# A change to a kernel

A Trainium2 kernel in raw Bass. Each change is traced through the code before it is run; then its result is given, and at the end why.

## The inputs

The reference program's inputs, by name, type and shape:

~~~text
x: float32 [3125, 128]
src: int32 [53125]
dst: int32 [53125]
edge_attr_32: float32 [53125, 32]
L0_gnn_Wq: float32 [128, 128]
L0_gnn_bq: float32 [128]
L0_gnn_Wk: float32 [128, 128]
L0_gnn_bk: float32 [128]
L0_gnn_Wv: float32 [128, 128]
L0_gnn_bv: float32 [128]
L0_gnn_We: float32 [32, 8]
L0_gnn_be: float32 [8]
L0_gnn_Wo: float32 [128, 128]
L0_gnn_bo: float32 [128]
L1_gnn_W: float32 [128, 128]
L1_gnn_b: float32 [128]
~~~

## The kernel

This version passes the check below. Parts that the changes do not touch are left out, as marked.

~~~python
from contextlib import ExitStack
import numpy as np
import concourse.bass as bass
from concourse import mybir
F32 = mybir.dt.float32
BF16 = mybir.dt.bfloat16
F16 = mybir.dt.float16
I32 = mybir.dt.int32
ALU = mybir.AluOpType
ACT = mybir.ActivationFunctionType
AX_X = mybir.AxisListType.X
P = 128
N = 3125
NT = 25
NPAD = NT * P
E = 53125
T = 13
GE = P * T
GROUPS = -(-E // GE)
H = 8
DH = 16
D = 128
EF = 32
C = H * (DH + 1)
HT = H * T
BIG = -1.0e30
EPS_LN = 1e-5
ATANH_MAX = 1.0 - 1e-5
SERIES_BELOW = 0.125
HI, LO = 50, 64
PCH = 5
CH = [(0, 4), (4, 8), (8, 12), (12, 13)]
NCH = len(CH)
TA = CH[2][1]
TB = CH[2][0]
class Steps:
    def __init__(self, nc, eng, sem, base):
        self.nc, self.eng, self.sem, self.base, self.k = nc, eng, sem, base, 0
    def mark(self, ins):
        self.k += 1
        ins.then_inc(self.sem, 1)
    def sync(self):
        self.eng.wait_ge(self.sem, self.base + self.k)
    def then(self, ins):
        self.mark(ins)
        self.eng.wait_ge(self.sem, self.base + self.k)
    def check(self, total):
        assert self.k == total, (self.k, total)
def wait_apart(eng, sem, value, passed):
    if not isinstance(value, int):
        value = eng.to_reg(value)
    eng.wait_ge(*passed)
    eng.wait_ge(sem, value)
NA = 11
NB = 5
N1 = 15
DG = GROUPS // 2
W = 32
ROW0 = [min(max(round((t + 0.5) * P * N / E - W / 2), 0), P - W) for t in range(T)]
BANKS = [(0, 4), (4, 8), (8, 12), (12, 16), (16, 20), (20, 24), (24, NT)]
HALVES = [(0, 4), (4, 7)]
ROUND = 12582912.0
SC = H + C + 1
TILES = GROUPS * T
DQ = 104
NE = 14
NN = 2
NE1 = 1
NN1 = 13
def rsqrt(link, y, v, t, meanwhile=None):
    nc_v = link.nc.vector
    def then(ins):
        link.mark(ins)
        if meanwhile:
            meanwhile()
        link.sync()
    then(nc_v.tensor_scalar(y.bitcast(I32), v.bitcast(I32), 1, None, ALU.logical_shift_right))
    then(nc_v.tensor_scalar(y.bitcast(I32), y.bitcast(I32), -1.0, float(0x5F3759DF), ALU.mult, ALU.add))
    for _ in range(3):
        then(nc_v.tensor_tensor(t, y, y, ALU.mult))
        then(nc_v.scalar_tensor_tensor(out=t, in0=t, scalar=-0.5, in1=v, op0=ALU.mult, op1=ALU.mult))
        then(nc_v.scalar_tensor_tensor(out=y, in0=t, scalar=1.5, in1=y, op0=ALU.add, op1=ALU.mult))
def build(nc, x, src_t, dst_t, dst_before, dst_after, dst_first, dst_run, src_run, attr, wqkv, bqkv, we, be, wo, bo, w1t, b1,
          ident_in, iota_in, imj_in, out):
    q_tab = nc.dram_tensor("q_tab", (NPAD, D), F32, kind="Internal").ap()
    kv_tab = nc.dram_tensor("kv_tab", (NPAD, 2 * D), F32, kind="Internal").ap()
    x2_tab = nc.dram_tensor("x2_tab", (NPAD, D + 1), F32, kind="Internal").ap()
    hs_tab = nc.dram_tensor("hs_tab", (NPAD, D), F32, kind="Internal").ap()
    dinv_tab = nc.dram_tensor("dinv_tab", (NPAD, 1), F32, kind="Internal").ap()
    od_tab = nc.dram_tensor("od_tab", (NPAD, 1), F32, kind="Internal").ap()
    state_tab = nc.dram_tensor("state_tab", (NPAD, SC), F32, kind="Internal").ap()
    sum_tab = nc.dram_tensor("sum_tab", (NPAD, D), F32, kind="Internal").ap()
    line_tab = nc.dram_tensor("line_tab", (2 * GROUPS, P), BF16, kind="Internal").ap()
    dloc_tab = nc.dram_tensor("dloc_tab", (TILES, P), BF16, kind="Internal").ap()
    with ExitStack() as ctx:
        def sb(name, shape, dt=F32):
            return ctx.enter_context(nc.sbuf_tensor(name, shape, dt))
        def pb(name, shape, dt=F32):
            return ctx.enter_context(nc.psum_tensor(name, shape, dt))
        def sem(name):
            return ctx.enter_context(nc.semaphore(name))
# ... lines 102 to 159 left out
        S = sb("S", [P, 2, T, P])
        ST = sb("ST", [P, 2, T, P])
# ... lines 162 to 177 left out
        R = sb("R", [P, 2, C + 1])
# ... lines 179 to 202 left out
        def place(tile, at, n=DG * T):
            return tile[:, at * DG * T:at * DG * T + n]
        def runs(words):
            return words.rearrange("p (g t) -> p g t", g=DG)
        early = S[:, 1].rearrange("p t e -> p (t e)")
        dst_run_i = runs(place(early, 1)).bitcast(I32)
# ... lines 209 to 216 left out
        def oh_key(t):
            at = t % 7 * NT * W
            return oh_keys[t // 7][:, at:at + NT * W]
        oh_node = wv[:].rearrange("p t c -> p (t c)").bitcast(BF16)[:, 0:T * P].rearrange("p (t k) -> p t k", t=T)
        counts = xt[:, :, 0:D]
# ... lines 222 to 279 left out
        s_qkv = sem("s_qkv")
        s_tab = [sem(f"s_tab{i}") for i in range(2)]
        s_oh = sem("s_oh")
        s_hist = sem("s_hist")
# ... lines 284 to 287 left out
        s_xwin = [sem(f"s_xwin{i}") for i in range(2)]
        s_kv = [[sem(f"s_kv{i}_{c}") for c in range(NCH)] for i in range(2)]
        s_S = sem("s_S")
        s_Sa = sem("s_Sa")
# ... lines 292 to 294 left out
        s_st = sem("s_st")
        s_qt = sem("s_qt")
        s_prod = sem("s_prod")
        s_bias = sem("s_bias")
        s_sc = sem("s_sc")
        s_v1 = sem("s_v1")
        s_v1T = sem("s_v1T")
        s_cf = sem("s_cf")
        s_cfT = sem("s_cfT")
        s_v2 = sem("s_v2")
        s_v2T = sem("s_v2T")
        s_cb = sem("s_cb")
        s_cbT = sem("s_cbT")
        s_dfac = sem("s_dfac")
        s_fac = sem("s_fac")
        s_facd = sem("s_facd")
        s_z = sem("s_z")
        s_p = sem("s_p")
        s_wv = sem("s_wv")
        s_agg = sem("s_agg")
        s_rc = sem("s_rc")
        s_R = sem("s_R")
        s_agn = sem("s_agn")
        s_agTp = sem("s_agTp")
        s_agT = sem("s_agT")
        s_o = sem("s_o")
        s_x2 = sem("s_x2")
        s_x2st = sem("s_x2st")
        s_xn2 = sem("s_xn2")
        s_xn2T = sem("s_xn2T")
        s_h2T = sem("s_h2T")
        s_h1 = sem("s_h1")
        s_nc = sem("s_nc")
        s_ln = sem("s_ln")
        s_dinv = sem("s_dinv")
        s_b1d = sem("s_b1d")
        s_hs = sem("s_hs")
        s_hsst = sem("s_hsst")
        s_dA = sem("s_dA")
        s_dB = sem("s_dB")
        s_dM = sem("s_dM")
        s_pad = sem("s_pad")
        s_x2l = [sem(f"s_x2l{i}") for i in range(NT // PCH)]
        s_odl = sem("s_odl")
        s_dvst = sem("s_dvst")
        s_odw = sem("s_odw")
        s_faults = sem("s_faults")
        s_faultsT = sem("s_faultsT")
        s_orderly = sem("s_orderly")
        s_idx1 = sem("s_idx1")
        s_shift1 = sem("s_shift1")
        s_ohr = sem("s_ohr")
        s_cnt = sem("s_cnt")
        s_cntc = sem("s_cntc")
        s_xw1 = [sem(f"s_xw1{i}") for i in range(2)]
        s_g1 = [sem(f"s_g1{i}") for i in range(2)]
        s_S1 = sem("s_S1")
        s_agg1 = sem("s_agg1")
        s_R1 = sem("s_R1")
        s_ss1 = sem("s_ss1")
        s_zz1 = sem("s_zz1")
        s_norm1 = sem("s_norm1")
        s_th1 = sem("s_th1")
        s_y1 = sem("s_y1")
        s_yst = sem("s_yst")
        s_d1 = sem("s_d1")
        (s_e_blank, s_e_init, s_e_idx, s_e_attr, s_e_rep, s_e_repT, s_e_bias, s_e_sc, s_e_scT, s_e_z, s_e_exp, s_e_wv,
         s_e_sum, s_e_new, s_e_own) = (s_stp, s_st, s_qt, s_prod, s_bias, s_sc, s_v1, s_v1T, s_cf, s_cfT, s_v2, s_v2T,
                                       s_cb, s_cbT, s_dA)
        s_e_got = s_kv[0]
        s_e_put = s_attr
        (s_n_got, s_n_agn, s_n_agTp, s_n_agT, s_n_o, s_n_x2, s_n_put, s_n_own) = (
            s_xwin[0], s_agn, s_agTp, s_agT, s_o, s_x2, s_x2st, s_dB)
        (s_e_blank1, s_e_init1, s_e_idx1, s_e_put1, s_e_rep1, s_e_repT1, s_e_same1, s_e_sum1, s_e_new1, s_e_own1) = (
            s_dfac, s_fac, s_facd, s_z, s_p, s_wv, s_agg, s_agg1, s_rc, s_R)
        s_e_got1 = s_g1
        (s_n_got1, s_n_z1, s_n_ss1, s_n_norm1, s_n_th1, s_n_y1, s_n_put1, s_n_own1) = (
            s_xw1[0], s_zz1, s_ss1, s_norm1, s_th1, s_y1, s_yst, s_d1)
        block = ctx.enter_context(nc.Block())
        def node_rows(tab):
            return tab.rearrange("(p n) d -> p n d", n=NT)
        sum_banks = [ps_r, ps_q[0]]
        count_banks = [ps_q[0], ps_q[1], ps_s[0], ps_s[1], ps_b, ps_c, ps_f]
        turned = [ps_f, ps_c]
        def h1_of(i):
            bank = [ps_q[0], ps_q[1], ps_s[0], ps_s[1], ps_b, ps_r, turned[1]][i // 4]
            return bank[:, i % 4 * D:(i % 4 + 1) * D]
        def known(g):
            return isinstance(g, int)
        def orderly(eng, passed):
            wait_apart(eng, s_orderly, 1, passed)
            return eng.to_reg(eng.value_load(orderly_i[0:1, 0:1], min_val=0, max_val=1))
        @block.sync
        def _(sp):
            for c in range(NT // PCH):
                rows = slice(PCH * c, PCH * c + PCH)
                sp.dma_start(xt[:, rows, 0:D], node_rows(x)[:, rows, :]).then_inc(s_xin[c], 16)
            for dst, src in ((wqkv_s[:], wqkv), (bqkv_s[:], bqkv.partition_broadcast(P)), (ident[:], ident_in)):
                sp.dma_start(dst, src).then_inc(s_w, 16)
            for dst, src in ((iota[:], iota_in), (imj[:], imj_in),
                             (dst_i[:].rearrange("p g t -> p (g t)"), dst_t),
                             (src_i[:].rearrange("p g t -> p (g t)"), src_t),
                             (before_i[:], dst_before), (after_i[:], dst_after),
                             (first_i[:], dst_first.partition_broadcast(P)),
                             (dst_run_i, dst_run.rearrange("p (g t) -> p g t", g=DG)),
                             (src_run_i[:].rearrange("p g t -> p (g t)"), src_run),
                             (be_s[:], be), (wo_s[:], wo),
                             (bo_s[:], bo), (w1_s[:], w1t), (b1_s[:], b1.partition_broadcast(P))):
                sp.dma_start(dst, src).then_inc(s_in, 16)
            sp.wait_ge(s_pool0, 1)
            for k in range(4):
                sp.dma_start(we4[EF * k:EF * k + EF, H * k:H * k + H], we).then_inc(s_in, 16)
            for c in range(NT // PCH):
                sp.wait_ge(s_qkv, PCH * (c + 1))
                rows = slice(PCH * c, PCH * c + PCH)
                sp.dma_start(node_rows(q_tab)[:, rows, :], qkv[:, c % 2, :, 0:D]).then_inc(s_tab[c % 2], 16)
                sp.dma_start(node_rows(kv_tab)[:, rows, :], qkv[:, c % 2, :, D:3 * D]).then_inc(s_tab[c % 2], 16)
            sp.wait_ge(s_partrow, 2)
            sp.dma_start(line_tab, part_rows[:]).then_inc(s_line_st, 16)
            sp.wait_ge(s_line_st, 16)
            sp.dma_start(line[:], line_tab.partition_broadcast(H)).then_inc(s_line, 16)
            sp.wait_ge(s_dlocrow, 1)
            sp.dma_start(dloc_tab.rearrange("(c q) p -> q c p", q=DQ), dloc_rows[:]).then_inc(s_dloc_st, 16)
            sp.wait_ge(s_base, 1)
            sp.wait_ge(s_tab[0], 32 * 3)
            sp.wait_ge(s_tab[1], 32 * 2)
            sp.wait_ge(s_dloc_st, 16)
            def base_of(g):
                return sp.value_load(base_i[0:1, g:g + 1] if known(g) else base_i[0:1, bass.ds(g, 1)],
                                     min_val=0, max_val=N - P)
            def load_dloc(g, b):
                if not (known(g) and g < 2):
                    wait_apart(sp, s_st, g - 1, (s_base, 1))
                sp.dma_start(dloc_b[:, b, :], dloc_tab.rearrange("(g t) p -> g (t p)", t=T)[bass.ds(g, 1), :]
                             .partition_broadcast(P)).then_inc(s_dlocb[b], 16)
            def load_edges(g, b):
                if not (known(g) and g < 2):
                    wait_apart(sp, s_bias, g - 1, (s_base, 1))
                sp.dma_start(attr_s[:, b, 0:3, :],
                             attr[bass.ds(g, 1), 0:3 * P, :].rearrange("o (k p) e -> p (o k) e", p=P)).then_inc(s_attr[b], 16)
                sp.dma_start(attr_s[0:EF, b, 3, :],
                             attr[bass.ds(g, 1), 3 * P:T * EF, :].rearrange("o p e -> p (o e)")).then_inc(s_attr[b], 16)
                load_dloc(g, b)
                w = base_of(g)
                if not (known(g) and g < 2):
                    wait_apart(sp, s_qt, NCH * (g - 1), (s_base, 1))
                sp.dma_start(qwin[:, b, :], q_tab[bass.ds(w, P), :]).then_inc(s_qwin[b], 16)
            def load_nodes(g, b):
                w = base_of(g)
                if not (known(g) and g < 2):
                    wait_apart(sp, s_x2, 2 * g - 2, (s_base, 1))
                sp.dma_start(xwin[:, b, 0:D], x[bass.ds(w, P), :]).then_inc(s_xwin[b], 16)
            def store_nodes(g, b):
                w = base_of(g)
                wait_apart(sp, s_x2, 2 * g + 2, (s_base, 1))
                if not (known(g) and g == 0):
                    wait_apart(sp, s_x2st, 16 * g, (s_base, 1))
                sp.dma_start(x2_tab[bass.ds(w, P), :], x2[:, b, :]).then_inc(s_x2st, 16)
# ... lines 453 to 490 left out
                sp.dma_start(od_t[:], od_tab.rearrange("(p n) o -> p (n o)", n=NT)).then_inc(s_odl, 16)
            for c in range(NT // PCH):
                rows = slice(PCH * c, PCH * c + PCH)
                sp.dma_start(xt[:, rows, :], node_rows(x2_tab)[:, rows, :]).then_inc(s_x2l[c], 16)
            sp.wait_ge(s_dinv, 1)
            sp.dma_start(dinv_tab.rearrange("(p n) o -> p (n o)", n=NT), dinv_t[:]).then_inc(s_dvst, 16)
            for c in range(NT // PCH):
                rows = slice(PCH * c, PCH * c + PCH)
                sp.wait_ge(s_hs, PCH * (c + 1))
                sp.dma_start(node_rows(hs_tab)[:, rows, :], hs_t[:, rows, :]).then_inc(s_hsst, 16)
            sp.wait_ge(s_dvst, 16)
            def load_window(g, b):
                w = base_of(g)
                if not (known(g) and g < 2):
                    wait_apart(sp, s_y1, g - 1, (s_base, 1))
                sp.dma_start(xwin[:, b, 0:D], x2_tab[bass.ds(w, P), 0:D]).then_inc(s_xw1[b], 16)
                sp.dma_start(xwin[:, b, D:D + 1], dinv_tab[bass.ds(w, P), :]).then_inc(s_xw1[b], 16)
            def store_out(g, b):
                w = base_of(g)
                wait_apart(sp, s_y1, g + 1, (s_base, 1))
                if not (known(g) and g == 0):
                    wait_apart(sp, s_yst, 16 * g, (s_base, 1))
                sp.dma_start(out[bass.ds(w, P), :], y_out[:, b, :]).then_inc(s_yst, 16)
            with sp.If_eq(in_order, 1):
                load_window(0, 0)
                load_window(1, 1)
                with sp.Fori(1, GROUPS // 2) as n:
                    for b in range(2):
                        store_out(2 * n + b - 2, b)
                        load_window(2 * n + b, b)
                store_out(GROUPS - 2, 0)
                store_out(GROUPS - 1, 1)
                sp.wait_ge(s_yst, 16 * GROUPS)
            with sp.Else():
                sp.wait_ge(s_e_blank1, 1)
                for i in range(NT):
                    sp.dma_start(sum_tab[P * i:P * i + P, :], e_new[:, 0:D]).then_inc(s_e_init1, 16)
                sp.wait_ge(s_e_put1, 16 * TILES)
                def node_tile(n, rows=P):
                    sp.dma_start(e_old[:, 0:D], sum_tab[bass.ds(n * P, P), :]).then_inc(s_n_got1, 16)
                    sp.dma_start(xwin[:, 0, 0:D], x2_tab[bass.ds(n * P, P), 0:D]).then_inc(s_n_got1, 16)
                    sp.dma_start(xwin[:, 0, D:D + 1], dinv_tab[bass.ds(n * P, P), :]).then_inc(s_n_got1, 16)
                    wait_apart(sp, s_n_y1, n + 1, (s_base, 1))
                    sp.dma_start(out[bass.ds(n * P, rows), :], y_out[0:rows, 0, :]).then_inc(s_n_put1, 16)
                    wait_apart(sp, s_n_put1, 16 * n + 16, (s_base, 1))
                with sp.Fori(0, NT - 1) as n:
                    node_tile(n)
                node_tile(NT - 1, N - (NT - 1) * P)
        @block.gpsimd
        def _(pool):
            nc.gpsimd.memset(we4[:], 0.0).then_inc(s_pool0, 1)
            pool.wait_ge(s_tab[0], 32 * 3)
            pool.wait_ge(s_tab[1], 32 * 2)
            def at(j):
                return bass.IndirectOffsetOnAxis(ap=e_idx[:, j:j + 1], axis=0)
            def gather(g, b):
                wait_apart(pool, s_idx, g + 1, (s_tab[0], 32 * 3))
                for c, (t0, t1) in enumerate(CH):
                    if c in (0, 2) and not (known(g) and g < 2):
                        wait_apart(pool, s_wv, 2 * g - 3 + c // 2, (s_tab[0], 32 * 3))
                    for t in range(t0, t1):
                        pool.indirect_dma_start(out=kv[:, b, t, :], out_offset=None, in_=kv_tab,
                                                in_offset=bass.IndirectOffsetOnAxis(ap=idx[:, b, t:t + 1], axis=0))\
                            .then_inc(s_kv[b][c], 16)
            in_order = orderly(pool, (s_tab[0], 32 * 3))
            with pool.If_eq(in_order, 1):
                gather(0, 0)
                gather(1, 1)
                with pool.Fori(1, GROUPS // 2) as n:
                    gather(2 * n, 0)
                    gather(2 * n + 1, 1)
            with pool.Else():
                pool.wait_ge(s_e_init, 16 * (NT + 1))
                with pool.Fori(0, TILES) as k:
                    wait_apart(pool, s_e_idx, 2 * k + 2, (s_tab[0], 32 * 3))
                    for i, (rows, tab, j) in enumerate(((e_query, q_tab, 0), (e_kv, kv_tab, 1), (e_old, state_tab, 0),
                                                        (e_od[:, 0:1], od_tab, 1))):
                        pool.indirect_dma_start(out=rows, out_offset=None, in_=tab, in_offset=at(j)).then_inc(s_e_got[i], 16)
                    wait_apart(pool, s_e_new, k + 1, (s_tab[0], 32 * 3))
                    pool.indirect_dma_start(out=state_tab, out_offset=at(0), in_=e_new, in_offset=None).then_inc(s_e_put[0], 16)
                    pool.indirect_dma_start(out=od_tab, out_offset=at(1), in_=e_od[:, 1:2], in_offset=None)\
                        .then_inc(s_e_put[1], 16)
            pool.wait_ge(s_hsst, 16 * (NT // PCH))
            def gather1(n, j):
                wait_apart(pool, s_idx1, n + 1, (s_tab[0], 32 * 3))
                if not (known(n) and n < 2):
                    wait_apart(pool, s_agg1, 2 * n - 2, (s_tab[0], 32 * 3))
                for t in range(T):
                    pool.indirect_dma_start(out=kv[:, j, t, 0:D], out_offset=None, in_=hs_tab,
                                            in_offset=bass.IndirectOffsetOnAxis(ap=idx[:, j, t:t + 1], axis=0))\
                        .then_inc(s_g1[j], 16)
            with pool.If_eq(in_order, 1):
                gather1(0, 0)
                gather1(1, 1)
                with pool.Fori(1, DG // 2) as m:
                    gather1(2 * m, 0)
                    gather1(2 * m + 1, 1)
            with pool.Else():
                pool.wait_ge(s_e_init1, 16 * NT)
                with pool.Fori(0, TILES) as k:
                    wait_apart(pool, s_e_idx1, 2 * k + 2, (s_tab[0], 32 * 3))
                    pool.indirect_dma_start(out=e_kv[:, 0:D], out_offset=None, in_=hs_tab, in_offset=at(1)).then_inc(s_e_got1[0], 16)
                    pool.indirect_dma_start(out=e_old[:, 0:D], out_offset=None, in_=sum_tab, in_offset=at(0))\
                        .then_inc(s_e_got1[1], 16)
                    wait_apart(pool, s_e_new1, k + 1, (s_tab[0], 32 * 3))
                    pool.indirect_dma_start(out=sum_tab, out_offset=at(0), in_=e_new[:, 0:D], in_offset=None)\
                        .then_inc(s_e_put1, 16)
        @block.vector
        def _(dve):
            V = nc.vector
            pre = Steps(nc, dve, s_dv0, 0)
            pre.mark(V.memset(ones_row[:], 1.0))
            for t in range(T):
                pre.mark(V.memset(row0[:, :, t:t + 1], float(ROW0[t])))
            V.memset(zero_rows[:], 0.0).then_inc(s_zero, 1)
            pre.mark(V.memset(c1[:], BIG))
            pre.mark(V.memset(c2[:], BIG))
            pre.mark(V.memset(R[:], 0.0))
            pre.mark(V.memset(wv[:], 1.0))
            def set_idx(g, b, ready):
                V.tensor_copy(idx[:, b, :], src_i[:, g, :] if known(g) else
                              src_i[:, bass.ds(g, 1), :].rearrange("p g t -> p (g t)")).then_inc(ready, 1)
            def stats(st, arrived):
                for c in range(NT // PCH):
                    dve.wait_ge(arrived[c], 16)
                    for i in range(PCH * c, PCH * c + PCH):
                        st.mark(V.bn_stats(st6[:, i, :], xt[:, i, 0:D]))
                    if c:
                        for i in range(PCH * (c - 1), PCH * c):
                            st.mark(V.bn_aggr(mv[:, i, :], st6[:, i, :]))
                    st.sync()
                for i in range(NT - PCH, NT):
                    st.mark(V.bn_aggr(mv[:, i, :], st6[:, i, :]))
                st.sync()
            stats(pre, s_xin)
            pre.then(V.tensor_scalar(ve[:], mv[:, :, 1], EPS_LN, None, ALU.add))
            rsqrt(pre, rs_a[:], ve[:], rs_t[:])
            dve.wait_ge(s_w, 16 * 3)
            pre.mark(V.tensor_scalar(wqkv_s[:, 0:D], wqkv_s[:, 0:D], DH ** -0.5, None, ALU.mult))
            pre.then(V.tensor_scalar(bqkv_s[:, 0:D], bqkv_s[:, 0:D], DH ** -0.5, None, ALU.mult))
            def norm_tile(i):
                if i >= 4:
                    dve.wait_ge(s_xnT, i - 3)
                V.tensor_scalar(xn[:, i % 4, :], xt[:, i, 0:D], mv[:, i, 0:1], rs_a[:, i:i + 1],
                                ALU.subtract, ALU.mult).then_inc(s_xn, 1)
            def qkv_tile(i):
                c = i // PCH
                dve.wait_ge(s_qkvp, i + 1)
                if i % PCH == 0 and c >= 2:
                    dve.wait_ge(s_tab[c % 2], 32 * (c // 2))
                V.tensor_tensor(qkv[:, c % 2, i % PCH, :], ps_q[i % 2][:, 0:3 * D], bqkv_s[:],
                                ALU.add).then_inc(s_qkv, 1)
# ... lines 643 to 713 left out
            def col(tile, g):
                return tile[:, g:g + 1] if known(g) else tile[:, bass.ds(g, 1)]
            def col3(tile, g):
                return (tile[:, g:g + 1, :] if known(g) else tile[:, bass.ds(g, 1), :]).rearrange("p g t -> p (g t)")
            def shift_matrix(g, b, used, ready):
                if not (known(g) and g < 2):
                    dve.wait_ge(used, g - 1)
                V.tensor_scalar(shift[:, b, :], imj[:], col(delta, g), None, ALU.is_equal).then_inc(ready, 1)
            def edge_one_hots(g, b, ready, t0):
                V.tensor_tensor(S[:, b, t0:T, :], col3(dloc, g)[:, t0:T].unsqueeze(2).to_broadcast([P, T - t0, P]),
                                iota[:].unsqueeze(1).to_broadcast([P, T - t0, P]), ALU.is_equal).then_inc(ready, 1)
            def row_one_hots(g, b):
                dve.wait_ge(s_dlocb[b], 16 * ((g - b) // 2 + 1) if known(g) else (g + (2 - b)) * 8)
                if not (known(g) and g < 2):
                    dve.wait_ge(s_qt, NCH * (g - 1))
                V.tensor_scalar(ST[:, b].rearrange("p t e -> p (t e)"), dloc_b[:, b, :], imj[:, 0:1], None, ALU.is_equal)\
                    .then_inc(s_st, 1)
# ... lines 731 to 744 left out
            def source_one_hots(g, b, parts=(0, 1)):
                if 0 in parts and not (known(g) and g < 2):
                    dve.wait_ge(s_hist, g - 1)
                for i in parts:
                    oh, part, m = ((oh_hi, hi_f, HI), (oh_lo, lo_f, LO))[i]
                    V.tensor_tensor(oh[:, b], col3(part, g).unsqueeze(1).to_broadcast([P, m, T]),
                                    rep_hi[:, 0:m, :], ALU.is_equal).then_inc(s_oh, 1)
            def add_counts(g):
                dve.wait_ge(s_hist, g + 1)
                if not (known(g) and g == 0):
                    dve.wait_ge(s_od, g)
                V.tensor_tensor(od_s[:], od_s[:], ps_f[0:HI, 3 * D:3 * D + LO], ALU.add).then_inc(s_od, 1)
            def flat(tile):
                return tile[:].rearrange("p h t -> p (h t)")
            def reset8(tile, g):
                return (tile[:, g:g + 1] if known(g) else tile[:, bass.ds(g, 1)]).rearrange("p g h t -> p (g h t)")
            def lines(g):
                return (line[:, g:g + 1, :] if known(g) else line[:, bass.ds(g, 1), :]).rearrange("p g t -> p (g t)")
            def mask8(tile, g):
                return col3(tile, g).unsqueeze(1).to_broadcast([P, H, T])
            def scores(g, b, st, more):
                def product(c):
                    t0, t1 = CH[c]
                    w = t1 - t0
                    dve.wait_ge(s_kv[b][c], 16 * w * ((g - b) // 2 + 1) if known(g) else (g + (2 - b)) * (8 * w))
                    dve.wait_ge(s_qt, NCH * g + c + 1)
                    if c >= 2:
                        st.sync()
                    V.tensor_tensor(prod[:, c % 2, 0:w, :], kv[:, b, t0:t1, 0:D],
                                    ps_q[c % 2][:, 0:w * D].rearrange("p (t d) -> p t d", d=D), ALU.mult).then_inc(s_prod, 1)
                def per_head(c):
                    t0, t1 = CH[c]
                    dve.wait_ge(s_prod, NCH * g + c + 1)
                    st.mark(V.tensor_reduce(sc[:, :, t0:t1].rearrange("p h t -> p t h"),
                                            prod[:, c % 2, 0:t1 - t0, :].rearrange("p t (h d) -> p t h d", d=DH),
                                            AX_X, ALU.add))
                product(0)
# ... lines 782 to 795 left out
            def scan_partitions(g, b, st):
                dve.wait_ge(s_v1T, g + 1)
                if not (known(g) and g < 2):
                    dve.wait_ge(s_cfT, g - 1)
                st.mark(V.tensor_copy(c1[:, b, 0:1], c1[:, 1 - b, P:P + 1]))
                V.tensor_tensor_scan(out=c1[:, b, 1:P + 1], data0=lines(g), data1=p_v1, initial=c1[:, 1 - b, P:P + 1],
                                     op0=ALU.add, op1=ALU.max).then_inc(s_cf, 1)
            def backward(g, b, st):
                dve.wait_ge(s_cfT, g + 1)
                st.then(V.tensor_tensor(tmp8[:], mask8(fwd_mask, g), p_c1.unsqueeze(2).to_broadcast([P, H, T]), ALU.add))
                st.then(V.tensor_tensor(f2[:], f1[:], tmp8[:], ALU.max))
                V.tensor_tensor_scan(out=flat(bx)[:, ::-1], data0=reset8(bwd_reset8, g), data1=flat(f2)[:, ::-1],
                                     initial=BIG, op0=ALU.add, op1=ALU.max).then_inc(s_v2, 1)
            def first_row(g, st):
                if not (known(g) and g == 0):
                    dve.wait_ge(s_rc, g)
                st.mark(V.tensor_scalar(isf[:], iota[0:H, :], col(ofirst[0:H], g), None, ALU.is_equal))
            def scan_partitions_back(g, b, st):
                dve.wait_ge(s_v2T, g + 1)
                V.tensor_tensor_scan(out=c2[:, 0:P][:, ::-1], data0=lines(g + GROUPS), data1=p_v2[:, ::-1],
                                     initial=BIG, op0=ALU.add, op1=ALU.max).then_inc(s_cb, 1)
                dve.wait_ge(s_cb, g + 1)
                st.then(V.tensor_tensor(dfac[:], c1[:, b, 0:1], c2[:, 0:1], ALU.subtract))
                V.tensor_scalar(dfac[:], dfac[:], 0.0, None, ALU.min).then_inc(s_dfac, 1)
            def shifted(g, b, st):
                dve.wait_ge(s_cbT, g + 1)
                st.then(V.tensor_tensor(tmp8[:], mask8(bwd_mask, g), p_c2.unsqueeze(2).to_broadcast([P, H, T]), ALU.add))
                st.then(V.tensor_tensor(tmp8[:], bx[:], tmp8[:], ALU.max))
                V.tensor_tensor(z[:], sc[:], tmp8[:], ALU.subtract).then_inc(s_z, 1)
            def factor(g):
                dve.wait_ge(s_fac, g + 1)
                V.scalar_tensor_tensor(out=facd[:], in0=ident[0:H, 0:H], scalar=fac[:], in1=ident[0:H, 0:H],
                                       op0=ALU.mult, op1=ALU.subtract).then_inc(s_facd, 1)
            def weigh(g, b):
                dve.wait_ge(s_p, g + 1)
                w4 = wv[:, :, 0:C].rearrange("p t (h e) -> p t h e", e=DH + 1)
                for t0, t1 in ((0, TB), (TB, T)):
                    V.tensor_tensor(w4[:, t0:t1, :, 0:DH], kv[:, b, t0:t1, D:2 * D].rearrange("p t (h d) -> p t h d", d=DH),
                                    w4[:, t0:t1, :, DH:DH + 1].to_broadcast([P, t1 - t0, H, DH]), ALU.mult).then_inc(s_wv, 1)
            def combine(g, b, st, edges, more, next_st):
                dve.wait_ge(s_rc, g + 1)
# ... lines 837 to 860 left out
            def new_rows(g, b):
                dve.wait_ge(s_o, g + 1)
                dve.wait_ge(s_xwin[b], 16 * ((g - b) // 2 + 1) if known(g) else (g + (2 - b)) * 8)
                if not (known(g) and g < 2):
                    dve.wait_ge(s_x2st, 16 * (g - 1))
                V.tensor_tensor(x2[:, b, 0:D], ps_f[:, D:2 * D], xwin[:, b, 0:D], ALU.add).then_inc(s_x2, 1)
                V.tensor_copy(x2[:, b, D:D + 1], R[:, b, C:C + 1]).then_inc(s_x2, 1)
            def square_norm(i):
                dve.wait_ge(s_xn2, i + 1)
                M_.mark(V.scalar_tensor_tensor(out=hsq[:, i % 2, :], in0=xn[:, i % 4, :], scalar=0.0, in1=xn[:, i % 4, :],
                                               op0=ALU.max, op1=ALU.mult, accum_out=ss_t[:, i:i + 1]))
            def step(g, b, edges=True, nodes=True, more=True, far=True):
                A = Steps(nc, dve, s_dA, NA * g)
                B = Steps(nc, dve, s_dB, NB * (g - 1))
# ... lines 875 to 899 left out
            def tile_ids(k, st, idx_ready, rep_ready):
                V.tensor_copy(e_idx[:, 0:1], dst_i[:].rearrange("p g t -> p (g t)")[:, bass.ds(k, 1)]).then_inc(idx_ready, 1)
                V.tensor_copy(e_idx[:, 1:2], src_i[:].rearrange("p g t -> p (g t)")[:, bass.ds(k, 1)]).then_inc(idx_ready, 1)
                dve.wait_ge(idx_ready, 2 * k + 2)
                st.then(V.tensor_copy(e_ids[:], e_idx[:]))
                V.tensor_scalar(dst_rep, iota[:], 0.0, e_ids[:, 0:1], ALU.mult, ALU.add).then_inc(rep_ready, 1)
                V.tensor_scalar(src_rep, iota[:], 0.0, e_ids[:, 1:2], ALU.mult, ALU.add).then_inc(rep_ready, 1)
# ... lines 907 to 944 left out
            def node_tile(n):
                st = Steps(nc, dve, s_n_own, NN * n)
                dve.wait_ge(s_n_got, 32 * n + 32)
                old3 = e_old[:, H:H + C].rearrange("p (h e) -> p h e", h=H)
                st.then(V.tensor_scalar(rden[:].unsqueeze(2), old3[:, :, DH:DH + 1], 1e-10, None, ALU.add))
                st.then(V.reciprocal(rden[:], rden[:]))
                V.tensor_tensor(agn[:].rearrange("p (h d) -> p h d", h=H), old3[:, :, 0:DH],
                                rden[:].unsqueeze(2).to_broadcast([P, H, DH]), ALU.mult).then_inc(s_n_agn, 1)
                dve.wait_ge(s_n_o, n + 1)
                V.tensor_tensor(x2[:, 0, 0:D], ps_f[:, D:2 * D], e_kv[:, 0:D], ALU.add).then_inc(s_n_x2, 1)
                V.tensor_copy(x2[:, 0, D:D + 1], e_old[:, H + C:SC]).then_inc(s_n_x2, 1)
                st.check(NN)
            def edge_tile1(k):
                st = Steps(nc, dve, s_e_own1, NE1 * k)
                tile_ids(k, st, s_e_idx1, s_e_rep1)
                dve.wait_ge(s_e_repT1, k + 1)
                V.tensor_scalar(same_dst, ps_s[0][:, 0:P], e_ids[:, 0:1], None, ALU.is_equal).then_inc(s_e_same1, 1)
                for s_got in s_e_got1:
                    dve.wait_ge(s_got, 16 * k + 16)
                dve.wait_ge(s_e_sum1, k + 1)
                V.tensor_tensor(e_new[:, 0:D], e_old[:, 0:D], ps_r[:, 0:D], ALU.add).then_inc(s_e_new1, 1)
                dve.wait_ge(s_e_put1, 16 * k + 16)
            def node_tile1(n):
# ... lines 968 to 979 left out
                st.check(NN1)
            in_order = orderly(dve, (s_tab[0], 32))
            with dve.If_eq(in_order, 1):
                row_one_hots(0, 0)
# ... lines 984 to 1002 left out
            M_ = Steps(nc, dve, s_dM, 0)
# ... lines 1004 to 1052 left out
            dve.wait_ge(s_h1, NT)
            for i in range(NT):
                dve.wait_ge(s_b1d, i + 1)
                V.scalar_tensor_tensor(out=hs_t[:, i, :], in0=h1_of(i), scalar=a_[:, i:i + 1], in1=b1d[:, i, :],
                                       op0=ALU.mult, op1=ALU.add).then_inc(s_hs, 1)
            V.memset(R[:, 1, :], 0.0).then_inc(s_R1, 1)
            dve.wait_ge(s_hs, NT)
            v_, y_, t_, a_ = [sm1[:, i:i + 1] for i in range(4)]
            def shift1(g, b):
                if not (known(g) and g < 2):
                    dve.wait_ge(s_agg1, g - 1)
                V.tensor_scalar(shift[:, b, :], imj[:], col(delta, g), None, ALU.is_equal).then_inc(s_shift1, 1)
            def run_one_hots(n, t):
                if t == 0 and not (known(n) and n == 0):
                    dve.wait_ge(s_cnt, 2 * n)
                V.tensor_scalar(oh_key(t), iota_key, run_col(src_key, n, t), None, ALU.is_equal).then_inc(s_ohr, 1)
                V.tensor_scalar(oh_node[:, t, :], iota_b[:], run_col(src_hi, n, t), None, ALU.is_equal).then_inc(s_ohr, 1)
            def run_col(tile, n, t):
                flat_ = tile.rearrange("p g t -> p (g t)")
                return flat_[:, n * T + t:n * T + t + 1] if known(n) else flat_[:, bass.ds(n * T + t, 1)]
            def out_rows(g, b, more=True, run=None):
                tiles = iter(range(T) if run is not None else ())
                def meanwhile():
                    for t in tiles:
                        run_one_hots(run, t)
                        break
                st = Steps(nc, dve, s_d1, N1 * g)
                dve.wait_ge(s_agg1, g + 1)
                V.tensor_copy(R[:, b, 0:D], sum_banks[b][:, 0:D]).then_inc(s_R1, 1)
                dve.wait_ge(s_R1, g + 2)
                dve.wait_ge(s_xw1[b], 16 * (g + 2 - b))
                st.then(V.tensor_scalar(agn[:], R[:, b, 0:D], xwin[:, b, D:D + 1], None, ALU.mult))
                if more:
                    shift1(g + 2, b)
                st.mark(V.scalar_tensor_tensor(out=hsq[:, 0, :], in0=agn[:], scalar=1.0, in1=agn[:], op0=ALU.mult,
                                               op1=ALU.mult, accum_out=ss[:]))
                meanwhile()
                st.sync()
                st.mark(V.tensor_scalar(v_, ss[:], 1e-30, None, ALU.max))
                meanwhile()
                st.sync()
                rsqrt(st, y_, v_, t_, meanwhile)
                V.tensor_tensor(nrm[:], ss[:], y_, ALU.mult).then_inc(s_norm1, 1)
                for _ in range(T):
                    meanwhile()
                dve.wait_ge(s_th1, g + 1)
                st.then(V.tensor_scalar(a_, y_, 1e15, th[:], ALU.min, ALU.mult))
                if not (known(g) and g < 2):
                    dve.wait_ge(s_yst, 16 * (g - 1))
                V.scalar_tensor_tensor(out=y_out[:, b, :], in0=agn[:], scalar=a_, in1=xwin[:, b, 0:D],
                                       op0=ALU.mult, op1=ALU.add).then_inc(s_y1, 1)
                st.check(N1)
            def pair(n, j, more=True, far=True):
                out_rows(2 * n, 0, more=more)
                if far:
                    dve.wait_ge(s_g1[j], 8 * T * (n + 2 - j))
                    set_idx(2 * n + 5, j, s_idx1)
                out_rows(2 * n + 1, 1, more=more, run=n + 2 if far else None)
            with dve.If_eq(in_order, 1):
                for t in range(T):
                    run_one_hots(0, t)
                for t in range(T):
                    run_one_hots(1, t)
                shift1(0, 0)
                shift1(1, 1)
                pair(0, 0)
                pair(1, 1)
                with dve.Fori(1, DG // 2 - 1) as m:
                    pair(2 * m, 0)
                    pair(2 * m + 1, 1)
                pair(DG - 2, 0, far=False)
                pair(DG - 1, 1, more=False, far=False)
            with dve.Else():
                V.memset(e_new, 0.0).then_inc(s_e_blank1, 1)
                dve.wait_ge(s_e_init1, 16 * NT)
                with dve.Fori(0, TILES) as k:
                    edge_tile1(k)
                with dve.Fori(0, NT) as n:
                    node_tile1(n)
        @block.scalar
        def _(act):
            A = nc.scalar
            for i in range(NT):
                act.wait_ge(s_xnT, i + 1)
                if i >= 2:
                    act.wait_ge(s_qkvp, i - 1)
                A.activation(hT[:, i % 2, :], ps_s[i % 2][:, 0:D], ACT.Relu).then_inc(s_hT, 1)
            act.wait_ge(s_dlocT, TILES // DQ)
            A.copy(dloc_rows[:].rearrange("q c p -> q (c p)"), ps_f[0:DQ, :]).then_inc(s_dlocrow, 1)
            act.wait_ge(s_in, 16 * 18)
            for t in range(T):
                A.copy(be_r[:, t, :], be_s[:]).then_inc(s_ber, 1)
            def one_hots(g, b, chunks):
                if 0 in chunks and not (known(g) and g < 2):
                    act.wait_ge(s_agg, g - 1)
                for c in chunks:
                    t0, t1 = CH[c]
                    for t in range(t0, t1):
                        A.activation(S[:, b, t, :], iota[:], ACT.Abs, bias=nloc[:, g, t:t + 1] if known(g) else
                                     nloc[:, bass.ds(g, 1), t:t + 1].rearrange("p g t -> p (g t)")).then_inc(s_Sab, 1)
                    act.wait_ge(s_Sab, TA * g + t1)
                    A.activation(S[:, b, t0:t1, :], S[:, b, t0:t1, :], ACT.Relu, bias=1.0, scale=-1.0).then_inc(s_Sa, 1)
            def agg_copy(g):
                act.wait_ge(s_agTp, g + 1)
                if not (known(g) and g == 0):
                    act.wait_ge(s_o, g)
                A.copy(agT[:], ps_f[:, 0:D]).then_inc(s_agT, 1)
            def carry_factor(g):
                act.wait_ge(s_dfac, g + 1)
                A.activation(fac[:], dfac[:], ACT.Exp).then_inc(s_fac, 1)
            def weights(g):
                act.wait_ge(s_z, g + 1)
                if not (known(g) and g == 0):
                    act.wait_ge(s_agg, g)
                A.activation(wv[:, :, 0:C].rearrange("p t (h e) -> p h t e", e=DH + 1)[:, :, :, DH], z[:], ACT.Exp)\
                    .then_inc(s_p, 1)
            def step(g, b, nodes=True, more=True):
                if more:
                    one_hots(g + 1, 1 - b, (0, 1))
                if nodes:
                    agg_copy(g - 1)
                if more:
                    one_hots(g + 1, 1 - b, (2,))
                carry_factor(g)
                weights(g)
# ... lines 1178 to 1208 left out
            def norm_part(g):
                act.wait_ge(s_norm1, g + 1)
                A.activation(th[:], nrm[:], ACT.Tanh).then_inc(s_th1, 1)
            def one_hots1(n, j):
                if not (known(n) and n < 2):
                    act.wait_ge(s_agg1, 2 * n - 2)
                g = 2 * n + 1
                for t0, t1 in CH:
                    for t in range(t0, t1):
                        A.activation(S[:, j, t, :], iota[:], ACT.Abs, bias=nloc[:, g, t:t + 1] if known(g) else
                                     nloc[:, bass.ds(g, 1), t:t + 1].rearrange("p g t -> p (g t)")).then_inc(s_Sab, 1)
                    act.wait_ge(s_Sab, TA * GROUPS + T * n + t1)
                    A.activation(S[:, j, t0:t1, :], S[:, j, t0:t1, :], ACT.Relu, bias=1.0, scale=-1.0).then_inc(s_S1, 1)
            def count_copies(n, k):
                if k == 0 and not (known(n) and n == 0):
                    act.wait_ge(s_agg1, 2 * n - 1)
                act.wait_ge(s_cnt, 2 * n + k + 1)
                i0, i1 = HALVES[k]
                for (h0, h1), bank in zip(BANKS[i0:i1], count_banks[i0:i1]):
                    A.copy(counts[:, h0:h1, :], bank[:, 0:(h1 - h0) * P].rearrange("p (h e) -> p h e", e=P))\
                        .then_inc(s_cntc, 1)
# ... lines 1230 to 1234 left out
                def pair(n, j, more=True, far=True):
                    if more:
                        count_copies(n + 1, 0)
                    norm_part(2 * n)
                    if more:
                        count_copies(n + 1, 1)
                    if far:
                        one_hots1(n + 2, j)
                    norm_part(2 * n + 1)
# ... lines 1244 to 1255 left out
        def _(pe):
            M = nc.tensor
            pe.wait_ge(s_w, 16 * 3)
            def turn_tile(i):
                pe.wait_ge(s_xn, i + 1)
                if i >= 2:
                    pe.wait_ge(s_hT, i - 1)
                M.transpose(ps_s[i % 2][:, 0:D], xn[:, i % 4, :], ident[:]).then_inc(s_xnT, 1)
# ... lines 1264 to 1294 left out
            def query(g, b, chunks):
                if 0 in chunks:
                    pe.wait_ge(s_qwin[b], 16 * ((g - b) // 2 + 1) if known(g) else (g + (2 - b)) * 8)
                for c in chunks:
                    t0, t1 = CH[c]
                    if c == chunks[0]:
                        pe.wait_ge(s_st, g + 1)
                    if not (known(g) and g == 0 and c < 2):
                        pe.wait_ge(s_prod, NCH * g + c - 1)
                    for t in range(t0, t1):
                        mm = M.matmul(ps_q[c % 2][:, (t - t0) * D:(t - t0 + 1) * D], ST[:, b, t, :], qwin[:, b, :],
                                      start=True, stop=True)
                    mm.then_inc(s_qt, 1)
# ... lines 1308 to 1381 left out
                    M.matmul(ps_b[:, 0:H], ones_row[:], be_s[:], start=True, stop=False)
                    M.matmul(ps_b[:, 0:H], e_attr, we4[0:EF, 0:H], start=False, stop=True).then_inc(s_e_bias, 1)
                    wait_apart(pe, s_e_sc, k + 1, past)
                    for h in range(H):
                        mm = M.transpose(ps_q[h // 4][:, h % 4 * P:(h % 4 + 1) * P], sc_rep[:, h, :], ident[:])
                    mm.then_inc(s_e_scT, 1)
                    wait_apart(pe, s_e_wv, 2 * k + 2, past)
                    M.matmul(ps_r[:, 0:C + 1], same_dst, e_wv, start=True, stop=True)
                    M.matmul(ps_r[:, C + 1:C + 2], same_src, e_wv[:, C:C + 1], start=True, stop=True).then_inc(s_e_sum, 1)
                with pe.Fori(0, NT) as n:
                    wait_apart(pe, s_n_agn, n + 1, past)
                    M.transpose(ps_f[:, 0:D], agn[:], ident[:]).then_inc(s_n_agTp, 1)
                    wait_apart(pe, s_n_agT, n + 1, past)
                    M.matmul(ps_f[:, D:2 * D], ones_row[:], bo_s[:], start=True, stop=False)
                    M.matmul(ps_f[:, D:2 * D], agT[:], wo_s[:], start=False, stop=True).then_inc(s_n_o, 1)
            def turn_node(i):
                pe.wait_ge(s_xn2, i + 1)
                if i >= 2:
                    pe.wait_ge(s_h2T, i - 1)
                M.transpose(turned[i % 2][:, 0:D], xn[:, i % 4, :], ident[:]).then_inc(s_xn2T, 1)
            turn_node(0)
            for i in range(NT):
                if i + 1 < NT:
                    turn_node(i + 1)
                pe.wait_ge(s_h2T, i + 1)
                M.matmul(h1_of(i), hT[:, i % 2, :], w1_s[:], start=True, stop=True).then_inc(s_h1, 1)
            def count(n):
                if not (known(n) and n == 0):
                    pe.wait_ge(s_cntc, len(BANKS) * n)
                if not (known(n) and n < 2):
                    pe.wait_ge(s_R1, 2 * n - 1)
                for (h0, h1), bank in zip(BANKS, count_banks):
                    M.matmul(bank[:, 0:(h1 - h0) * P], zeros_b[:, 0:P], zeros_b[:, 0:(h1 - h0) * P], start=True, stop=False)
                for k, (i0, i1) in enumerate(HALVES):
                    for t in range(T):
                        if k == 0 and t % 4 == 0:
                            pe.wait_ge(s_ohr, 2 * T * n + 2 * min(t + 4, T))
                        for (h0, h1), bank in zip(BANKS[i0:i1], count_banks[i0:i1]):
                            mm = M.matmul(bank[:, 0:(h1 - h0) * P].rearrange("p (h e) -> p h e", e=P)
                                          [:, :, ROW0[t]:ROW0[t] + W],
                                          oh_node[:, t, :], oh_key(t)[:, h0 * W:h1 * W], start=False, stop=t == T - 1)
                    mm.then_inc(s_cnt, 1)
            def carried(g, b):
                pe.wait_ge(s_shift1, g + 1)
                pe.wait_ge(s_R1, g + 1)
                M.matmul(sum_banks[b][:, 0:D], shift[:, b, :], R[:, 1 - b, 0:D], start=False, stop=True).then_inc(s_agg1, 1)
            def counted_sums(n):
                for i in range(NT):
                    if i in (0, BANKS[HALVES[1][0]][0]):
                        pe.wait_ge(s_cntc, len(BANKS) * n + HALVES[0 if i == 0 else 1][1])
                    M.matmul(ps_r[:, 0:D], counts[:, i, :], hs_t[:, i, :], start=(i == 0), stop=False)
                carried(2 * n, 0)
            def gathered_sums(n, j, more=True):
                pe.wait_ge(s_cntc, len(BANKS) * (n + 1) + (1 if more else 0))
                pe.wait_ge(s_S1, NCH * (n + 1))
                pe.wait_ge(s_g1[j], 8 * T * (n + 2 - j))
                for t in range(T):
                    M.matmul(sum_banks[1][:, 0:D], S[:, j, t, :], kv[:, j, t, 0:D], start=(t == 0), stop=False)
                carried(2 * n + 1, 1)
            def pair(n, j, more=True):
                counted_sums(n)
                if more:
                    count(n + 1)
                gathered_sums(n, j, more)
            with pe.If_eq(in_order, 1):
                pe.wait_ge(s_hs, NT)
                count(0)
                pair(0, 0)
                pair(1, 1)
                with pe.Fori(1, DG // 2 - 1) as m:
                    pair(2 * m, 0)
                    pair(2 * m + 1, 1)
                pair(DG - 2, 0)
                pair(DG - 1, 1, more=False)
            with pe.Else():
                with pe.Fori(0, TILES) as k:
                    wait_apart(pe, s_e_rep1, 2 * k + 2, past)
                    M.transpose(ps_s[0][:, 0:P], dst_rep, ident[:]).then_inc(s_e_repT1, 1)
                    wait_apart(pe, s_e_same1, k + 1, past)
                    wait_apart(pe, s_e_got1[0], 16 * k + 16, past)
                    M.matmul(ps_r[:, 0:D], same_dst, e_kv[:, 0:D], start=True, stop=True).then_inc(s_e_sum1, 1)
def kernel(**inputs):
    import concourse.bacc as _bacc
    from concourse.bass_utils import run_bass_kernel_spmd as _run
    a = {k: np.ascontiguousarray(v) for k, v in inputs.items()}
    def filled(v, rows, value=0):
        full = np.full((rows,) + v.shape[1:], value, v.dtype)
        full[:len(v)] = v
        return full
    def lanes(v):
        return v.reshape(GROUPS, P, T).transpose(1, 0, 2)
    def in_runs(v):
        return v.reshape(DG, 2, T, P)[:, 0]
    src = filled(a["src"], GROUPS * GE, N)
    dst = filled(a["dst"], GROUPS * GE, N)
    runs = dst.reshape(GROUPS * P, T)
    before = np.concatenate([np.full(1, -1, np.int32), runs[:-1, T - 1]]).reshape(GROUPS, P).T
    after = np.concatenate([runs[1:, 0], np.full(1, -1, np.int32)]).reshape(GROUPS, P).T
    attr = filled(a["edge_attr_32"], GROUPS * GE).reshape(GROUPS, P, T * EF).transpose(0, 2, 1)
    rows, cols = np.indices((P, P)).astype(np.float32)
    ins = {
        "x": filled(a["x"], NPAD),
        "src_t": lanes(src).reshape(P, GROUPS * T),
        "dst_t": lanes(dst).reshape(P, GROUPS * T),
        "dst_before": before, "dst_after": after,
        "dst_first": dst[::GE][None, :],
        "dst_run": in_runs(dst).transpose(2, 0, 1).reshape(P, DG * T),
        "src_run": in_runs(src).transpose(2, 0, 1).reshape(P, DG * T),
        "attr": attr,
        "wqkv": np.concatenate([a["L0_gnn_Wq"], a["L0_gnn_Wk"], a["L0_gnn_Wv"]], axis=1),
        "bqkv": np.concatenate([a["L0_gnn_bq"], a["L0_gnn_bk"], a["L0_gnn_bv"]])[None, :],
# ... lines 1493 to 1499 left out
    aps = {k: nc.dram_tensor(f"in_{k}", v.shape, mybir.dt.from_np(v.dtype), kind="ExternalInput").ap()
           for k, v in ins.items()}
    out = nc.dram_tensor("out", (N, D), F32, kind="ExternalOutput").ap()
    build(nc, out=out, **aps)
    r = _run(nc, [{f"in_{k}": v for k, v in ins.items()}], core_ids=[0])
    return r.results[0]["out"]
~~~

## The check

Each version is built for the chip and then run in the instruction-level simulator with its race detector on. The run must end, and the outputs must be finite and agree with the reference within bounds. A version can fail by a data race, a semaphore race, a deadlock, NaN or inf, wrong values, a read of memory that it has not written, or a refusal by the build. The simulator fills memory that was never written with NaN and refuses most reads of bytes that still belong to an earlier tile. The race detector takes semaphore waits and drains, with what follows from them, as order. Queue order serves between TensorE's matmuls and transposes, except in the row-tile case below; on another engine it does not order a compute instruction's write after an earlier compute instruction's read, whatever the distance. It also counts as data races, when nothing orders them, two engines on one PSUM bank and 32-partition quadrant, reads included; two matmuls from different row tiles of one tiling mode into one bank and quadrant; and two Pool instructions in which different Q7 cores both read or both write the same 16 partitions, the cores being counted from each operand's start partition. A wait on an engine's compute instruction covers its earlier compute instructions. Most reads of SBUF or PSUM bytes last written under another tensor's name are refused, padding included.

## Change 1, to the kernel above

~~~diff
--- before.py
+++ after.py
@@ -32,6 +32,7 @@
 CH = [(0, 4), (4, 8), (8, 12), (12, 13)]
 NCH = len(CH)
 TA = CH[2][1]
+FLIGHT = 3
 TB = CH[2][0]
 class Steps:
     def __init__(self, nc, eng, sem, base):
@@ -543,12 +544,18 @@
             pool.wait_ge(s_tab[1], 32 * 2)
             def at(j):
                 return bass.IndirectOffsetOnAxis(ap=e_idx[:, j:j + 1], axis=0)
+            def landed(g, b, t):
+                for c, (t0, t1) in enumerate(CH):
+                    if t0 <= t < t1:
+                        wait_apart(pool, s_kv[b][c], 8 * (t1 - t0) * (g - b) + 16 * (t - t0 + 1), (s_tab[0], 32 * 3))
             def gather(g, b):
                 wait_apart(pool, s_idx, g + 1, (s_tab[0], 32 * 3))
                 for c, (t0, t1) in enumerate(CH):
                     if c in (0, 2) and not (known(g) and g < 2):
                         wait_apart(pool, s_wv, 2 * g - 3 + c // 2, (s_tab[0], 32 * 3))
                     for t in range(t0, t1):
+                        if t >= FLIGHT:
+                            landed(g, b, t - FLIGHT)
                         pool.indirect_dma_start(out=kv[:, b, t, :], out_offset=None, in_=kv_tab,
                                                 in_offset=bass.IndirectOffsetOnAxis(ap=idx[:, b, t:t + 1], axis=0))\
                             .then_inc(s_kv[b][c], 16)
@@ -576,6 +583,8 @@
                 if not (known(n) and n < 2):
                     wait_apart(pool, s_agg1, 2 * n - 2, (s_tab[0], 32 * 3))
                 for t in range(T):
+                    if t >= FLIGHT:
+                        wait_apart(pool, s_g1[j], 8 * T * (n - j) + 16 * (t - FLIGHT + 1), (s_tab[0], 32 * 3))
                     pool.indirect_dma_start(out=kv[:, j, t, 0:D], out_offset=None, in_=hs_tab,
                                             in_offset=bass.IndirectOffsetOnAxis(ap=idx[:, j, t:t + 1], axis=0))\
                         .then_inc(s_g1[j], 16)
~~~

### Trace

1. The diff, hunk by hunk.
   - Hunk 1 adds the Python constant `FLIGHT = 3`; it touches no memory.
   - Hunk 2 adds `landed(g, b, t)`, a Pool wait on `s_kv[b][c]`, and calls it in `gather` before each gather with t >= 3. The tiles are `kv[:, b, t, :]`, read from `kv_tab` through `idx`.
   - Hunk 3 adds a Pool wait on `s_g1[j]` in `gather1` for t >= 3. The tiles are `kv[:, j, t, 0:D]`, read from `hs_tab`.
   - No shape, index, buffer, PSUM bank or increment changes.

2. Are the targets computed correctly? `landed` uses `8 * (t1 - t0) * (g - b) + 16 * (t - t0 + 1)`.
   - For g=0, b=0, t=3, the call is `landed(0,0,0)`: chunk 0, 0 + 16 = 16.
   - For g=2, b=0, same place: 8\*4\*2 + 16 = 80. The first visit left 64, so this is 64 + 16.
   - For g=3, b=1: 8\*4\*2 + 16 = 80, the same.
   - The last wait of a gather, t=12, asks for tile 9: chunk 2, 16\*2 = 32 above the base.
   - In `gather1`, the base is `8 * T * (n - j)`. For n=2, j=0 it is 208 = 16\*13, one earlier visit. These counts agree with the DVE's `16 * w * ((g - b) // 2 + 1)`.

3. Can Pool hang on these waits? Each target counts only gathers issued earlier on the same queue: at t=3 tiles 0, 1 and 2 are out (48 possible, 16 wanted), and at t=12 chunk 2 has all four out (64 possible, 32 wanted). In-flight gathers need nothing further from Pool. The `s_wv` wait at c=2 comes before tile 8 and depends on the previous use of the buffer, as before. The `passed` pair `(s_tab[0], 32 * 3)` was already met above. No cycle arises.

4. Are the new operands legal? `wait_apart` turns a non-integer value into a register with `eng.to_reg(value)`, and `8 * w * (g - b) + const` is the same kind of linear expression that other calls use. The call is on `pool`, which issues these DMAs. `landed` matches exactly one chunk per tile, because `CH` partitions 0..12.

5. Which increments can meet each new wait? All tiles of one chunk do `.then_inc(s_kv[b][c], 16)` on one semaphore. Run g=0, b=0:
   - t=0, 1, 2 issue with no wait between them, each adding 16 to `s_kv[0][0]`.
   - t=3 waits for `s_kv[0][0]` >= 16, and three DMAs can supply those 16.
   - t=4 waits for >= 32 while four DMAs (0..3) are issued, of which only tiles 0 and 1 were meant to be complete.
   - t=6 waits for 64, the full chunk, which is unambiguous.
   - t=7 waits for `s_kv[0][1]` >= 16 with tiles 4, 5, 6 out.

6. Does queue order close this? The Trainium skill's DMA page says a DMA is split over up to 16 engines that finish independently, that DMAs through one engine are not ordered in completion, and that two DMAs in flight sharing a semaphore can satisfy a threshold with mixed engine completions. Tile 1's or 2's increments can therefore meet the 16 before tile 0 has landed. Nothing printed orders the increments of tiles 0, 1 and 2: they follow each other on Pool with only `s_idx` and `s_tab` waits before them. This is a wait that different increments can meet.

7. How do the earlier waits compare? The DVE waits for the whole chunk: 64 on `s_kv[0][0]` at g=0, while the next writer of that semaphore, `gather(2, 0)`, first waits on `s_wv`. `store_nodes` waits for `s_x2st` >= 16\*g before issuing another increment. `stats` uses a separate `s_xin[c]` per chunk. Those thresholds have a fixed set of contributors; the new ones do not.

8. `gather1` for n=0: t=3 waits for `s_g1[0]` >= 16 with tiles 0..2 out, and t=4 waits for 32 with 0..3 out. The same fault occurs on every new wait there, since all 13 tiles share `s_g1[j]`.

9. Is data also harmed? No consumer relies on the new waits. PE and DVE still wait for full counts, and the guards on overwriting `kv` (`s_wv`, `s_agg1`) stand. Values would stay right and no new data race follows. `scores` is partly left out, but its printed product wait suffices for this point.

10. Weighing. The arithmetic, liveness and data ordering hold. The ambiguous partial threshold appears in the first gather, at t=3 of `gather(0, 0)`, on every schedule, whatever the actual arrival order. The forecast is a semaphore race on `s_kv[0][0]`. The remaining doubt is whether the detector takes completions on one Pool queue as ordered.

Verdict before the run: it fails with a semaphore race (chance of passing: 10 in 100).

### Result

The version failed with a semaphore race.

~~~text
SemaphoreRace: Pool (I-800) waits for semaphore $143 s_kv0_0 >= 16, which can be met by Pool (I-790) (incremented it to 16) and also by Pool (I-796) (incremented it to 48): on hardware the wait may pass after either.
~~~

## Trying a fix

Step 5 found it: I-800 is the wait at t=3 of `gather(0, 0)` for `s_kv0_0` >= 16; I-790 fits tile 0 and I-796 tile 2, whose total is 48. A repair must count every gather issued; step 8's `gather1` waits need the same.

~~~diff
--- before.py
+++ after.py
@@ -547,6 +547,6 @@
             def landed(g, b, t):
                 for c, (t0, t1) in enumerate(CH):
-                    if t0 <= t < t1:
-                        wait_apart(pool, s_kv[b][c], 8 * (t1 - t0) * (g - b) + 16 * (t - t0 + 1), (s_tab[0], 32 * 3))
+                    if t0 < t and t1 > t - FLIGHT:
+                        wait_apart(pool, s_kv[b][c], 8 * (t1 - t0) * (g - b) + 16 * (min(t, t1) - t0), (s_tab[0], 32 * 3))
             def gather(g, b):
                 wait_apart(pool, s_idx, g + 1, (s_tab[0], 32 * 3))
@@ -555,6 +555,6 @@
                         wait_apart(pool, s_wv, 2 * g - 3 + c // 2, (s_tab[0], 32 * 3))
                     for t in range(t0, t1):
-                        if t >= FLIGHT:
-                            landed(g, b, t - FLIGHT)
+                        if t and t % FLIGHT == 0:
+                            landed(g, b, t)
                         pool.indirect_dma_start(out=kv[:, b, t, :], out_offset=None, in_=kv_tab,
                                                 in_offset=bass.IndirectOffsetOnAxis(ap=idx[:, b, t:t + 1], axis=0))\
@@ -584,6 +584,6 @@
                     wait_apart(pool, s_agg1, 2 * n - 2, (s_tab[0], 32 * 3))
                 for t in range(T):
-                    if t >= FLIGHT:
-                        wait_apart(pool, s_g1[j], 8 * T * (n - j) + 16 * (t - FLIGHT + 1), (s_tab[0], 32 * 3))
+                    if t and t % FLIGHT == 0:
+                        wait_apart(pool, s_g1[j], 8 * T * (n - j) + 16 * t, (s_tab[0], 32 * 3))
                     pool.indirect_dma_start(out=kv[:, j, t, 0:D], out_offset=None, in_=hs_tab,
                                             in_offset=bass.IndirectOffsetOnAxis(ap=idx[:, j, t:t + 1], axis=0))\
~~~

At t=3 the target is 48, the sum of tiles 0 to 2; at t=6 it is 64 and 32, at t=9 64 and 16, at t=12 64. Later gathers are issued after the wait, so none can meet it. At most `FLIGHT` gathers of one call stay in flight. Every target is already issued, so no deadlock follows. The remaining risk is a wrong base in the loops, but both bases equal full earlier visits. Chance of passing: 90 in 100.

The patched version passed the check.

The run confirms the full-count waits in `gather` and `gather1` together; neither hunk was tested alone, and the patched version was not run on a chip. The patch cures the fault, but gives up the sliding window: each group of three drains first. "A repair must count every gather issued" is too strong: one semaphore per in-flight slot also serves. The limit still does not span calls: `gather(1, 1)` can start beside tile 12.

## Why change 1 failed

The deciding rule is the check's: increments left unordered must not be able to meet a wait in different ways. Before the change `gather` had no partial waits; consumers took full counts, and `s_wv` and `s_agg1` held back the next visit's increments.

On a chip the wait could pass early (not run), but it only paces Pool. The failing version would lose its in-flight limit, not its data.

The trace in hindsight. Steps 5 and 6 decided it, and they hold in what they conclude. Step 6 says that only `s_idx` and `s_tab` waits come before the three gathers, but `orderly(pool, ...)` also waits on `s_orderly` there, which does not order the gathers among themselves. Step 7 is too broad in saying that the new thresholds have no fixed set of contributors: the waits of `gather` at t=6 and t=10 ask for the full total of their chunk, as step 5 says for t=6. The result settles the doubt in step 10 for this wait: the increments of these gathers on the Pool queue do not count as ordered. Step 8's second fault recounts: at t=12 the wait on `s_g1[j]` in the first visit asks for 160 while 12 gathers could give 192. The patched version asks for the full 192 there. Step 9 leans on `scores`, partly left out, but the `product` wait it uses is printed.

To carry over. When waits are added to limit the DMAs in flight, list at each wait every issued DMA that increments that semaphore. The threshold should count every one of them that is not itself ordered after the increments that the wait counts. Otherwise each in-flight slot can have its own semaphore, with every consumer wait changed to match.
